# A change to a kernel

A Trainium2 kernel in raw Bass. Each change is traced through the code before it is run; then its result is given, and at the end why.

## The inputs

The reference program's inputs, by name, type and shape:

~~~text
x: float32 [1250, 512]
src: int32 [20000]
dst: int32 [20000]
edge_weight: float32 [20000]
node_vec1: float32 [1250, 1]
L0_gnn_W: float32 [512, 512]
L1_gnn_f_w1: float32 [64, 16]
L1_gnn_f_b1: float32 [16]
L1_gnn_f_w2: float32 [16, 16]
L1_gnn_f_b2: float32 [16]
L1_gnn_s1_w: float32 [4, 16, 512]
L1_gnn_s1_b: float32 [4, 512]
L1_gnn_b1_w: float32 [4, 16, 512]
L1_gnn_b1_b: float32 [4, 512]
L1_gnn_wq: float32 [4, 512, 512]
L1_gnn_bq: float32 [4, 512]
L1_gnn_wk: float32 [4, 512, 512]
L1_gnn_bk: float32 [4, 512]
L1_gnn_wv: float32 [4, 512, 512]
L1_gnn_bv: float32 [4, 512]
L1_gnn_wo: float32 [4, 512, 512]
L1_gnn_bo: float32 [4, 512]
L1_gnn_s2_w: float32 [4, 16, 512]
L1_gnn_s2_b: float32 [4, 512]
L1_gnn_b2_w: float32 [4, 16, 512]
L1_gnn_b2_b: float32 [4, 512]
L1_gnn_m_w1: float32 [4, 512, 512]
L1_gnn_m_b1: float32 [4, 512]
L1_gnn_m_w2: float32 [4, 512, 512]
L1_gnn_m_b2: float32 [4, 512]
L2_gnn_eps: float32 [1]
L2_gnn_W1: float32 [512, 512]
L2_gnn_b1: float32 [512]
L2_gnn_gamma1: float32 [512]
L2_gnn_beta1: float32 [512]
L2_gnn_W2: float32 [512, 512]
L2_gnn_b2: float32 [512]
L2_gnn_gamma2: float32 [512]
L2_gnn_beta2: float32 [512]
L3_gnn_Ws: float32 [8, 512, 64]
L3_gnn_Wb: float32 [8, 64]
L3_gnn_a_w: float32 [8, 128]
L3_gnn_a_b: float32 [8]
~~~

## The kernel

This version passes the check below. Parts that the changes do not touch are left out, as marked.

~~~python
from contextlib import ExitStack
import numpy as np
import concourse.bass as bass
from concourse import mybir
ALU = mybir.AluOpType
ACT = mybir.ActivationFunctionType
AX = mybir.AxisListType
F32 = mybir.dt.float32
F32R = mybir.dt.float32r
BF16 = mybir.dt.bfloat16
F16 = mybir.dt.float16
I32 = mybir.dt.int32
NODES, DIM, EDGES = 1250, 512, 20000
TILE = 125
# ... lines 15 to 20 stand in the diff
CHUNKS = DIM // 128
BANK = 512
# ... lines 23 to 30 left out
def packer(nc, start):
    at = [start]
    def place(name, shape, dtype):
        size = int(np.prod(shape[1:])) * (2 if dtype in (BF16, F16) else 4)
        t = nc.alloc_sbuf_tensor_at(name, shape, dtype, offset=SBUF_BASE + at[0])
        at[0] += -(-size // 32) * 32
        return t
    return place
def edge_bands(nc, fx, psum, src, dst, weight, count_rows):
    with ExitStack() as ctx:
        def sem(name):
            return ctx.enter_context(nc.semaphore(name))
        place = packer(nc, WORK1)
# ... lines 44 to 46 left out
        cols = place("edge_columns", [128, 3, ETILES], F32)
        parts = place("weight_parts", [128, ETILES, 3], BF16)
# ... lines 49 to 56 stand in the diff
        ext = place("tile_extremes", [128, 2, 2], F32)
        ext_b = place("tile_extremes_spread", [128, 2, 2, BANDS], F32)
# ... lines 59 to 66 left out
        count_src, weight_src, ident, ones = fx.count_src, fx.weight_src, fx.ident, fx.ones
# ... lines 68 to 78 left out
        oh_free = sem("onehots_used")
# ... lines 80 to 93 left out
        def _(sp):
# ... lines 95 to 101 left out
            def store(i):
                for s in range(2):
                    b = 2 * i + s
                    sp.wait_ge(band_copied, b + 1)
                    sp.dma_start(count_rows[bass.ds(b * BAND, BAND), :], bands[0:BAND, s, :]).then_inc(stored[s], 16)
# ... lines 107 to 132 left out
        def _(dve):
# ... lines 134 to 149 left out
            for c, n in ((0, 128), (1, 32)):
                for e in range(2):
                    v.tensor_scalar(ext_b[0:n, e, c, :], ones[0:n, 0:BANDS], ext[0:n, e, c:c + 1], None,
                                    ALU.mult).then_inc(spread, 1)
# ... lines 154 to 186 left out
            step(v.tensor_tensor_scan(row[0:1, 4, :], row[0:1, 3, :], row[0:1, 2, :], 0.0, ALU.mult, ALU.add))
            step(v.tensor_tensor(row[0:1, 5, :], row[0:1, 4, :], row[0:1, 2, :], ALU.subtract))
            step(v.tensor_tensor(row[0:1, 2, :], row[0:1, 5, :], row[0:1, 0, :], ALU.subtract))
            step(v.tensor_scalar(row[0:1, 2, :], row[0:1, 2, :], float(PAIRS), None, ALU.add))
# ... lines 191 to 194 left out
            with dve.Fori(0, BANDS // 2) as i:
                begin = load(dve, 0, 2 * i)
                for s in range(2):
# ... lines 198 to 204 stand in the diff
                        dve.wait_ge(oh_free, n + 1)
                        v.tensor_tensor(plain, ids[0:TILE, bass.ds(b * BAND, BAND)].unsqueeze(1).broadcast_to([TILE, 2, BAND]),
                                        cols[0:TILE, 1, bass.ds(t, 2)].unsqueeze(2).broadcast_to([TILE, 2, BAND]),
                                        ALU.is_equal).then_inc(band_half, 1)
                        v.tensor_scalar(onehot[0:TILE, bass.ds(at, 1), 0, :], ids[0:TILE, 0:NODES],
                                        cols[0:TILE, 0, bass.ds(t, 1)], None, ALU.is_equal).then_inc(oh_ready, 1)
                        dve.wait_ge(band_half, n + 1)
                        v.tensor_tensor(
                            station[0:TILE, bass.ds(at, 1), :, 1:4, :].rearrange("p a q k j -> p (a q) k j"),
                            plain.unsqueeze(2).broadcast_to([TILE, 2, 3, BAND]),
                            parts[0:TILE, bass.ds(t, 2), :].unsqueeze(3).broadcast_to([TILE, 2, 3, BAND]),
                            ALU.mult).then_inc(oh_ready, 1)
                        v.tensor_scalar(onehot[0:TILE, bass.ds(at, 1), 1, :], ids[0:TILE, 0:NODES],
                                        cols[0:TILE, 0, bass.ds(t + 1, 1)], None, ALU.is_equal).then_inc(oh_ready, 1)
                    begin = end
        @block.tensor
        def _(pe):
# ... lines 222 to 233 left out
            for k in range(2):
                mm = pe.matmul(psum[0:1, 5 * BANK + 64 * k:5 * BANK + 64 * k + BANDS], span[0:BANDS, k:k + 1],
# ... lines 236 to 244 stand in the diff
                        mm = pe.matmul(region(s)[:, a:z], station[0:TILE, bass.ds(at, 1), q, :, :].rearrange("p a k j -> p (a k j)"),
                                       onehot[0:TILE, bass.ds(at, 1), q, a:z], start=start and q == 0, stop=True,
                                       skip_group_check=True)
                mm.then_inc(oh_free, 1)
            def turn_band(b, s, first):
                pe.wait_ge(band_copied, b + 1)
                for u in range(3):
                    if u >= 2 or not first:
                        pe.wait_ge(unturn, 3 * b + u - 1)
                    for j in range(4 * u, min(4 * u + 4, TILES)):
                        mm = pe.transpose(unit(s + u)[0:TILE, (j % 4) * 128:(j % 4) * 128 + 128],
                                          bands[:, s, j * TILE:(j + 1) * TILE], ident[:, :])
                    mm.then_inc(turn, 1)
            def pair_of(i, first_pair):
                begin = load(pe, 0, 2 * i)
                for s in range(2):
                    end = load(pe, 1, 2 * i + s)
# ... lines 262 to 264 left out
                    with pe.Fori(begin + 1, end) as n:
                        product(s, n, False)
                    begin = end
# ... lines 268 to 270 left out
            turn_band(BANDS - 1, 1, False)
# ... lines 272 to 279 stand in the diff
                    act.wait_ge(summed, 2 * b)
                for u in range(3):
                    act.wait_ge(turn, 3 * b + u + 1)
                    n = min(4, TILES - 4 * u)
                    view = unit(s + u)[0:TILE, 0:n * 128].rearrange("p (j k d) -> p j k d", k=4, d=BAND)
                    nc.scalar.activation(count_src[0:TILE, 4 * u:4 * u + n, bass.ds(b * BAND, BAND)], view[:, :, 0, :],
                                         ACT.Copy)
                    nc.scalar.activation(split[0:TILE, s, 4 * u:4 * u + n, :, :], view[:, :, 1:4, :],
                                         ACT.Copy).then_inc(unturn, 1)
            def pair_of(i, first_pair):
                for s in range(2):
                    b = 2 * i + s
                    end = load(act, 1, b)
                    if s == 1 or not first_pair:
                        copy_units(b - 1, 1 - s, not first_pair)
# ... lines 295 to 301 stand in the diff
                pair_of(i, False)
# ... lines 303 to 309 left out
WORK_AT = VALUES_AT + TILES * DIM * 4
# ... lines 311 to 314 left out
ROW_TAIL = 2 * CHUNKS * DIM * 4
PI = float(np.pi)
class Fixed:
    def __init__(self, nc):
        place = packer(nc, FIXED_AT)
        self.passed = nc.alloc_semaphore("waits_passed")
        self.ident = place("identity", [128, 128], F32)
        self.ones = place("all_ones", [128, 128], F32)
        self.eps = place("norm_eps", [128, 1], F32)
        self.tiny = place("log_floor", [128, 1], F32)
        self.stats = place("norm_stats", [128, 2, 6], F32)
# ... lines 326 to 331 stand in the diff
        self.nodes = packer(nc, WORK_AT)("nodes", [128, TILES, DIM], F32)
# ... lines 333 to 338 left out
def norm_stats(dve, fx, at, rows, own, own_value, var_ready):
    dve.bn_stats(fx.stats[0:TILE, at, :], rows).then_inc(own, 1)
    wait_apart(dve, fx, own, own_value)
    dve.bn_aggr(fx.moments[0:TILE, at, :], fx.stats[0:TILE, at, :]).then_inc(var_ready, 1)
def norm_std(nc, fx, at, std_ready):
    nc.scalar.activation(fx.std[0:TILE, at:at + 1], fx.moments[0:TILE, at, 1:2], ACT.Sqrt,
                         bias=fx.eps[0:TILE, :]).then_inc(std_ready, 1)
def norm_rows(dve, fx, at, out, rows, own, own_value):
    dve.reciprocal(fx.rstd[0:TILE, at:at + 1], fx.std[0:TILE, at:at + 1]).then_inc(own, 1)
    dve.wait_ge(own, own_value)
    return dve.tensor_scalar(out, rows, fx.moments[0:TILE, at, 0:1], fx.rstd[0:TILE, at:at + 1],
                             ALU.subtract, ALU.mult)
def log_counts(dve, counts, logs, scale, ready, own, steps):
    steps[0] += 1
    dve.tensor_scalar(logs, logs, scale, None, ALU.mult).then_inc(own, 1)
    dve.wait_ge(own, steps[0])
    steps[0] += 1
    dve.tensor_scalar(counts, counts, 0.0, MASKED, ALU.is_equal, ALU.mult).then_inc(own, 1)
    dve.wait_ge(own, steps[0])
    dve.tensor_tensor(counts, counts, logs, ALU.add).then_inc(ready, 1)
def first_layer(nc, fx, psum, x, w0, noise, f_w1, f_b1, f_w2, f_b2, bq, bk, b1, kept):
    with ExitStack() as ctx:
        def sem(name):
            return ctx.enter_context(nc.semaphore(name))
        place = packer(nc, TURNED_AT + TILES * WIDE * 4)
        sum_t = place("edge_sums_turned", [128, CHUNKS, NODES], F32)
        w_sb = place("first_weight", [128, CHUNKS, DIM], F32)
        place = packer(nc, VALUES_AT)
# ... lines 367 to 371 left out
        place = packer(nc, HEADW_AT)
# ... lines 373 to 397 left out
        std_ready = sem("std_ready")
        rstd_own = sem("rstd_step")
        normed = sem("nodes_normed")
# ... lines 401 to 474 left out
        def _(act):
# ... lines 476 to 478 left out
            nc.scalar.activation(inner[:, :], psum[0:COND, 3 * BANK:3 * BANK + NODES], ACT.Silu,
                                 bias=fb1[:, :]).then_inc(inner_ready, 1)
            act.wait_ge(cond_prod, 1)
            nc.scalar.activation(plain[:, :], psum[0:96, 0:NODES], ACT.Identity, bias=fb2[:, :]).then_inc(cond_ready, 1)
            for t in range(TILES):
                if t >= 2:
                    act.wait_ge(log_ready, t - 1)
                nc.scalar.activation(logs[0:TILE, t % 2, :], fx.count_src[0:TILE, t, 0:NODES], ACT.Ln,
                                     bias=fx.tiny[0:TILE, :]).then_inc(log_plain, 1)
# ... lines 488 to 530 left out
def second_layer(nc, fx, psum, spill, wq, wk, wv, wo, m1, m2, bv, bo, b2, s1, sb1, t1, tb1, s2, sb2, t2, tb2):
    with ExitStack() as ctx:
        def sem(name):
            return ctx.enter_context(nc.semaphore(name))
        place = packer(nc, TURNED_AT)
        y_h = place("turned_high", [128, CHUNKS, NODES], F32R)
        y_l = place("turned_low", [128, CHUNKS, NODES], F32R)
        place = packer(nc, SLOT_A_AT)
        wa = [place(f"slot_a_{p}", [128, CHUNKS, DIM], F32R) for p in ("high", "low")]
        row_a = place("slot_a_bias_row", [128, DIM], F32)
        attended = packer(nc, SLOT_A_AT)("attended_turned", [128, HEADS1, NODES], F32)
        place = packer(nc, SLOT_B_AT)
        wb = [place(f"slot_b_{p}", [128, CHUNKS, DIM], F32R) for p in ("high", "low")]
        row_b = place("slot_b_bias_row", [128, DIM], F32)
        place = packer(nc, SLOT_B_AT)
        qk = [[place(f"{w}_{p}", [128, NODES], F32R) for p in ("high", "low")] for w in ("queries", "keys")]
        place = packer(nc, VALUES_AT)
        v_h = place("values_high", [128, TILES, DIM], BF16)
        v_l = place("values_low", [128, TILES, DIM], BF16)
        hidden = packer(nc, VALUES_AT)("hidden_rows", [128, 2, CHUNKS, 250], F32)
        place = packer(nc, WORK_AT + TILES * DIM * 4)
        xn = place("normed_rows", [128, 2, DIM], F32)
        yr = place("conditioned_rows", [128, 2, DIM], F32)
        vf = place("value_rows", [128, 2, DIM], F32)
        place = packer(nc, WORK_AT)
# ... lines 556 to 561 left out
        place = packer(nc, CONDS_AT + 5024)
        sw = place("condition_weight_parts", [96, 2, DIM], F32R)
        raw = place("condition_weights", [32, 2, DIM], F32)
        stage = place("weight_stage", [128, 2, DIM], F32)
        pair_y = (y_h, y_l)
        def sem(name):
            return ctx.enter_context(nc.semaphore("L1_" + name))
        raw_loaded = sem("raw_loaded")
        conds_ready = sem("conds_ready")
        cond_own = sem("cond_own")
        stage_w0 = sem("stage_w0")
        stage_w1 = sem("stage_w1")
        split_high = sem("split_high")
        w_ready = sem("w_ready")
        bv_loaded = sem("bv_loaded")
        bo_loaded = sem("bo_loaded")
        b2_loaded = sem("b2_loaded")
        x_spilled = sem("x_spilled")
        x_back = sem("x_back")
        mod_ready = sem("mod_ready")
        stats_own = sem("stats_own")
# ... lines 583 to 588 stand in the diff
        y_low = sem("y_low")
        v_prod = sem("v_prod")
        v_sum = sem("v_sum")
        v_high = sem("v_high")
        v_low = sem("v_low")
        proj_prod = sem("proj_prod")
        proj_high = sem("proj_high")
# ... lines 596 to 625 left out
        def bank(n):
            return psum[:, n * BANK:(n + 1) * BANK]
# ... lines 628 to 633 left out
        def row_scores(dve, scores, i, T, scale):
            p = fx.peak[0:TILE, i % 2]
            dve.tensor_tensor_reduce(prob[0:TILE, i % 2, :], scores, fx.count_src[0:TILE, i, 0:NODES], scale, MASKED,
                                     ALU.add, ALU.max, p[:, 0:1]).then_inc(scored, 1)
            dve.wait_ge(scored, T + 1)
            dve.tensor_scalar(p[:, 1:2], p[:, 0:1], MASKED * 1e-5, -1.0, ALU.max, ALU.mult).then_inc(peaked, 1)
        def row_mass(dve, i, T):
# ... lines 641 to 644 left out
            dve.reciprocal(m[:, 2:3], m[:, 1:2]).then_inc(inverted, 1)
        block = ctx.enter_context(nc.Block())
        @block.sync
        def _(sp):
# ... lines 649 to 652 left out
            def rows_of(w, b, c):
                return w[bass.ds(b, 1), c * 128:(c + 1) * 128, :].rearrange("a p n -> (a p) n")
            def head_of(w, b, h):
                return w[bass.ds(b, 1), :, h * HDIM1:(h + 1) * HDIM1].rearrange("a (c p) n -> p (a c) n", p=128)
            def condition(b, mats, ph):
                if ph == 1:
                    sp.wait_ge(conds_ready, 2 * b + 1)
                for k, (w, bias) in enumerate(mats):
                    sp.dma_start(raw[0:COND, k, :], w[bass.ds(b, 1)].rearrange("a c n -> (a c) n")).then_inc(raw_loaded, 16)
                    sp.dma_start(raw[COND:COND + 1, k, :], bias[bass.ds(b, 1), :]).then_inc(raw_loaded, 16)
            def bias_row(out, v, b, done):
                sp.dma_start(out[:, :], v[bass.ds(b, 1), :].broadcast_to([128, DIM])).then_inc(done, 16)
            sp.wait_ge(w_ready, 2)
            with sp.Fori(0, LAYERS1) as b:
                condition(b, ((s1, sb1), (t1, tb1)), 0)
                for i in range(4):
                    weight(b, i, rows_of(wv, b, i))
                bias_row(row_b, bv, b, bv_loaded)
                for i in (0, 1):
                    weight(b, 4 + i, head_of((wq, wk)[i], b, 0))
                sp.wait_ge(y_ready, 20 * b + 10)
                sp.dma_start(spill.rearrange("(t p) d -> p t d", p=TILE), fx.nodes[0:TILE]).then_inc(x_spilled, 16)
                for i in range(2, 8):
                    weight(b, 4 + i, head_of((wq, wk)[i % 2], b, i // 2))
                    if i == 3:
                        condition(b, ((s2, sb2), (t2, tb2)), 1)
                for i in (0, 1):
                    weight(b, 12 + i, rows_of(wo, b, i))
                sp.wait_ge(qk_done, 40 * b + 40)
                bias_row(row_b, bo, b, bo_loaded)
                sp.wait_ge(o_done, 20 * b + 20)
                sp.wait_ge(x_spilled, 16 * b + 16)
                sp.dma_start(fx.nodes[0:TILE], spill.rearrange("(t p) d -> p t d", p=TILE)).then_inc(x_back, 16)
                for i in (2, 3):
                    weight(b, 12 + i, rows_of(wo, b, i))
                for i in (0, 1):
                    weight(b, 16 + i, rows_of(m1, b, i))
                sp.wait_ge(att_low, 4 * b + 4)
                bias_row(row_a, b2, b, b2_loaded)
                for i in (2, 3):
                    weight(b, 16 + i, rows_of(m1, b, i))
                for i in range(4):
                    weight(b, 20 + i, rows_of(m2, b, i))
        @block.gpsimd
        def _(pool):
            def split(b, i, high, low):
# ... lines 699 to 704 left out
                nc.gpsimd.tensor_tensor(low, st, high.bitcast(F32), ALU.subtract).then_inc(w_ready, 1)
            def condition(b, ph):
                wait_apart(pool, fx, raw_loaded, 64 * (2 * b + ph + 1))
                nc.gpsimd.tensor_copy(sw[64:96], raw[:, :, :]).then_inc(cond_own, 1)
                wait_apart(pool, fx, cond_own, 4 * b + 2 * ph + 1)
                nc.gpsimd.tensor_copy(sw[0:32], raw[:, :, :]).then_inc(cond_own, 1)
                pool.wait_ge(cond_own, 4 * b + 2 * ph + 2)
                nc.gpsimd.tensor_tensor(sw[32:64], raw[:, :, :], sw[0:32].bitcast(F32), ALU.subtract).then_inc(conds_ready, 1)
                pool.wait_ge(conds_ready, 2 * b + ph + 1)
# ... lines 714 to 716 left out
            with pool.Fori(0, LAYERS1) as b:
                condition(b, 0)
                for i in range(4):
# ... lines 720 to 729 stand in the diff
                        if h > 0 or j >= 2:
                            pool.wait_ge(rows_prod, T - 1)
                        wait_apart(pool, fx, inverted, T + 1)
                        nc.gpsimd.tensor_scalar(mass_diag[0:TILE, j % 2, :], fx.ident[0:TILE, 0:TILE],
                                                fx.mass[0:TILE, j, 2:3], None, ALU.mult).then_inc(diagonal, 1)
# ... lines 735 to 740 left out
                        pool.wait_ge(diagonal, 40 * b + 20)
                        condition(b, 1)
                pool.wait_ge(qk_done, 40 * b + 40)
                for i in range(4):
                    split(b, 12 + i, wb[0][:, i, :], wb[1][:, i, :])
                pool.wait_ge(bo_loaded, 16 * b + 16)
                pool.wait_ge(x_back, 16 * b + 16)
                for t in range(TILES):
                    nc.gpsimd.tensor_tensor(fx.nodes[0:TILE, t, :], fx.nodes[0:TILE, t, :], row_b[0:TILE, :],
                                            ALU.add).then_inc(x_biased, 1)
                pool.wait_ge(att_low, 4 * b + 4)
                for i in range(4):
                    split(b, 16 + i, wa[0][:, i, :], wa[1][:, i, :])
                pool.wait_ge(o_prod, 10 * b + 10)
                for i in range(4):
                    split(b, 20 + i, wb[0][:, i, :], wb[1][:, i, :])
                pool.wait_ge(b2_loaded, 16 * b + 16)
                for t in range(TILES):
                    pool.wait_ge(y_ready, 20 * b + 10 + t + 1)
                    nc.gpsimd.tensor_tensor(fx.nodes[0:TILE, t, :], fx.nodes[0:TILE, t, :], row_a[0:TILE, :],
                                            ALU.add).then_inc(x2_biased, 1)
                pool.wait_ge(x2_biased, 10 * b + 10)
                pool.wait_ge(h_prod, 20 * b + 20)
        @block.tensor
        def _(pe):
            def modulation(b, ph, t):
                pe.wait_ge(conds_ready, 2 * b + ph + 1)
                if t >= 2:
                    pe.wait_ge(y_ready, 20 * b + 10 * ph + t - 1)
                for k in range(2):
                    mm = pe.matmul(bank(4 * (t % 2) + k)[0:TILE], fx.cond[:, cols(t)], sw[:, k, :], start=True, stop=True)
                mm.then_inc(mod_ready, 1)
            def turn_rows(b, ph, t):
                pe.wait_ge(y_ready, 20 * b + 10 * ph + t + 1)
                if t >= 2:
                    pe.wait_ge(y_low, 20 * b + 10 * ph + t - 1)
                for c in range(CHUNKS):
                    mm = pe.transpose(bank(4 * (t % 2) + 2)[:, c * TILE:(c + 1) * TILE], yr[0:TILE, t % 2, c * 128:(c + 1) * 128],
                                      fx.ident[0:TILE, 0:TILE])
                mm.then_inc(y_turned, 1)
            def rows_product(t, n, weights):
                for c in range(CHUNKS):
                    mm = three(pe, bank(n)[0:TILE], [p[:, c, cols(t)] for p in pair_y], [p[:, c, :] for p in weights],
                               c == 0, c == CHUNKS - 1)
# ... lines 785 to 802 stand in the diff
                        pe.wait_ge(v_sum, 10 * b + 10)
                    else:
                        pe.wait_ge(pt_low, 120 * b + 30 * h)
                        pe.wait_ge(rows_copied, 20 * b + 5 * h)
                    for c in range(6):
# ... lines 808 to 815 left out
                    for i in range(LAG_STEPS):
# ... lines 817 to 849 left out
                        if 2 <= i <= TILES + 1:
# ... lines 851 to 855 left out
                            pe.matmul(bank(6)[:, cols(j % 2)],
                                      fx.ones[0:TILE, :], mass_diag[0:TILE, j % 2, :], start=True, stop=True,
                                      skip_group_check=True).then_inc(rows_prod, 1)
                pe.wait_ge(att_low, 4 * b + 4)
# ... lines 860 to 873 stand in the diff
                    if n >= 2:
# ... lines 875 to 889 left out
        def _(act):
            def turned_high(b, ph, t):
                act.wait_ge(y_turned, 20 * b + 10 * ph + t + 1)
                nc.scalar.activation(y_h[:, :, cols(t)], bank(4 * (t % 2) + 2)[:, 0:4 * TILE].rearrange("p (c n) -> p c n", c=4),
                                     ACT.Copy).then_inc(y_high, 1)
# ... lines 895 to 908 stand in the diff
                act.wait_ge(x_spilled, 16 * b + 16)
                for h in range(HEADS1):
                    for c in range(6):
                        w, (a, z) = c // 3, ((0, 500), (500, 1000), (1000, NODES))[c % 3]
                        wait_apart(act, fx, proj_prod, 24 * b + 6 * h + c + 1)
                        nc.scalar.activation(qk[w][0][:, a:z], bank(6 + c % 2)[:, 0:z - a], ACT.Identity,
                                             bias=fx.qkb[:, w, bass.ds(HEADS1 * b + h, 1)]).then_inc(proj_high, 1)
                    for i in range(LAG_STEPS):
                        T = 40 * b + 10 * h + i
                        if 1 <= i <= TILES:
                            j = i - 1
                            for u in range(3):
# ... lines 921 to 923 left out
                                nc.scalar.activation(dst, src, ACT.Copy).then_inc(pt_high, 1)
                        if i < TILES:
                            act.wait_ge(peaked, T + 1)
                            nc.scalar.activation(prob[0:TILE, i % 2, :], prob[0:TILE, i % 2, :], ACT.Exp,
                                                 bias=fx.peak[0:TILE, i % 2, 1:2],
                                                 accum_out=fx.mass[0:TILE, i, 0:1]).then_inc(exped, 1)
                        if i >= 3 and i % 2 == 1:
                            g = (i - 3) // 2
                            act.wait_ge(rows_prod, 40 * b + 10 * h + 2 * g + 2)
                            if h > 0 or g >= 2:
# ... lines 934 to 944 stand in the diff
                    for j in range(CHUNKS):
                        wait_apart(act, fx, h_prod, 20 * b + 4 * n + j + 1)
                        nc.scalar.activation(hidden[:, n % 2, j, :], bank(4 * (n % 2) + j)[:, 0:250], ACT.Relu,
                                             bias=fx.qkb[:, 2, bass.ds(CHUNKS * b + j, 1)]).then_inc(h_rows, 1)
        @block.vector
        def _(dve):
# ... lines 951 to 968 stand in the diff
                dve.wait_ge(y_high, 20 * b + 10 * ph + t + 1)
                dve.tensor_tensor(y_l[:, :, cols(t)], bank(4 * (t % 2) + 2)[:, 0:4 * TILE].rearrange("p (c n) -> p c n", c=4),
                                  y_h[:, :, cols(t)].bitcast(F32), ALU.subtract).then_inc(y_low, 1)
            dve.memset(fx.peak[0:1, 0, 0:1], 0.0).then_inc(x_done, TILES)
            with dve.Fori(0, LAYERS1) as b:
# ... lines 974 to 993 stand in the diff
                        w, (a, z) = c // 3, ((0, 500), (500, 1000), (1000, NODES))[c % 3]
                        dve.wait_ge(proj_high, 24 * b + 6 * h + c + 1)
                        dve.scalar_tensor_tensor(qk[w][1][:, a:z], bank(6 + c % 2)[:, 0:z - a],
                                                 fx.qkb[:, w, bass.ds(HEADS1 * b + h, 1)], qk[w][0][:, a:z].bitcast(F32),
                                                 ALU.add, ALU.subtract).then_inc(proj_low, 1)
                    for i in range(LAG_STEPS):
# ... lines 1000 to 1005 left out
                        if 1 <= i <= TILES:
                            row_mass(dve, i - 1, T - 1)
                            j = i - 1
                            for u in range(3):
# ... lines 1010 to 1013 left out
                                dve.tensor_tensor(dst, src, high, ALU.subtract).then_inc(pt_low, 1)
                        if i >= 4 and i % 2 == 0:
# ... lines 1016 to 1018 left out
                            dve.tensor_tensor(attended[:, h, 250 * g:250 * g + 250],
                                              bank(5)[:, 0:250], mass_rows[:, g % 2, :],
                                              ALU.mult).then_inc(o_done, 1)
                dve.wait_ge(o_done, 20 * b + 20)
                for c in range(CHUNKS):
                    dve.tensor_copy(y_h[:, c, :], attended[:, c, :]).then_inc(att_high, 1)
                for c in range(CHUNKS):
# ... lines 1026 to 1032 stand in the diff
                        dve.tensor_tensor(fx.nodes[0:TILE, i, :], bank(4 * (i % 2) + 3)[0:TILE], fx.nodes[0:TILE, i, :],
# ... lines 1034 to 1043 stand in the diff
                    dve.tensor_copy(y_h[:, :, at], hidden[:, n % 2]).then_inc(h_high, 1)
                    dve.wait_ge(h_high, 5 * b + n + 1)
                    dve.tensor_tensor(y_l[:, :, at], hidden[:, n % 2], y_h[:, :, at].bitcast(F32),
                                      ALU.subtract).then_inc(h_low, 1)
                for t in range(TILES):
                    dve.wait_ge(m_prod, 10 * b + t + 1)
                    dve.wait_ge(x2_biased, 10 * b + t + 1)
                    dve.tensor_tensor(fx.nodes[0:TILE, t, :], bank(4 + t % 4)[0:TILE], fx.nodes[0:TILE, t, :],
                                      ALU.add).then_inc(x_done, 1)
def third_layer(nc, fx, psum, kept, count_rows, eps, w1, b1, g1, be1, w2, b2, g2, be2):
    with ExitStack() as ctx:
        def sem(name):
            return ctx.enter_context(nc.semaphore("L2_" + name))
        before = packer(nc, VALUES_AT)("layer_input", [128, TILES, DIM], F32)
        counts = packer(nc, LOGS_AT)("counts_by_target", [128, TILES, WIDE], F32)
        place = packer(nc, TURNED_AT)
        plane = [place(f"batch_plane_{k}", [128, CHUNKS, NODES], F32) for k in range(2)]
        place = packer(nc, SLOT_A_AT)
# ... lines 1062 to 1066 left out
        moments = place("batch_moments", [128, 2, 2], F32)
# ... lines 1068 to 1070 left out
        std_ready, rstd_own, normed = sem("std_ready"), sem("rstd_step"), sem("nodes_normed")
# ... lines 1072 to 1077 left out
        def bank(n):
            return psum[:, n * BANK:(n + 1) * BANK]
        block = ctx.enter_context(nc.Block())
        @block.sync
        def _(sp):
# ... lines 1083 to 1085 left out
            sp.dma_start(factor[:, 0:1], eps.rearrange("(a b) -> a b", a=1).broadcast_to([128, 1])).then_inc(w_loaded, 16)
# ... lines 1087 to 1092 left out
        def _(dve):
            dve.wait_ge(in_loaded, 16)
            for i in range(TILES + 1):
                if i < TILES:
                    row = fx.nodes[0:TILE, i, :]
                    dve.tensor_tensor(row, row, before[0:TILE, i, :], ALU.add).then_inc(joined, 1)
# ... lines 1099 to 1110 left out
            for t in range(TILES):
                at = counts[0:TILE, t, t * TILE:(t + 1) * TILE]
                dve.tensor_tensor(at, at, diagonal[0:TILE, :], ALU.add).then_inc(diag_ready, 1)
            for n in range(2 * CHUNKS):
                k, j = n // CHUNKS, n % CHUNKS
                u = plane[1 - k][:, j, :]
                at = n % 2
# ... lines 1118 to 1143 left out
        def _(act):
# ... lines 1145 to 1151 left out
            def apply(n):
# ... lines 1153 to 1157 left out
                nc.scalar.activation(u, u, (ACT.Relu, ACT.Identity)[k], bias=affine[:, n % 2, 3:4],
                                     scale=affine[:, n % 2, 2:3]).then_inc(applied, 1)
            for n in range(2 * CHUNKS):
                k, j = n // CHUNKS, n % CHUNKS
                act.wait_ge(prod, CHUNKS + n + 1)
                nc.scalar.activation(plane[1 - k][:, j, :], region(n), ACT.Identity,
                                     bias=lanes[:, 3 * k, j:j + 1]).then_inc(copied, 1)
# ... lines 1165 to 1203 left out
def fourth_layer(nc, fx, psum, count_rows, ws, wb, a_w, a_b, out):
    with ExitStack() as ctx:
        def sem(name):
            return ctx.enter_context(nc.semaphore("L3_" + name))
        logs = packer(nc, LOGS_AT)("log_counts_by_target", [128, TILES, WIDE], F32)
        place = packer(nc, TURNED_AT)
# ... lines 1210 to 1213 left out
        after = WORK_AT + TILES * DIM * 4
        place = packer(nc, after)
# ... lines 1216 to 1221 left out
        place = packer(nc, after)
# ... lines 1223 to 1226 left out
        place = packer(nc, after)
        w_sb = place("projection_weights", [128, CHUNKS, DIM], F32)
        row_b = place("projection_bias_row", [128, DIM], F32)
# ... lines 1230 to 1235 left out
        prod, copied, v_prod, v_sum = sem("products"), sem("products_copied"), sem("value_products"), sem("values_summed")
        v_high, v_low, r_prod, r_sum, r_ready = (sem("values_high"), sem("values_low"), sem("target_products"),
# ... lines 1238 to 1242 left out
        stat_own, var_ready, std_ready = sem("stats_step"), sem("variance_ready"), sem("std_ready")
        rstd_own, normed = sem("rstd_step"), sem("normed")
        def region(c):
            return psum[:, (c % 2) * 3 * BANK:(c % 2) * 3 * BANK + NODES]
        def bank(n):
            return psum[:, n * BANK:(n + 1) * BANK]
# ... lines 1249 to 1277 left out
        def _(pool):
# ... lines 1279 to 1284 left out
            with pool.Fori(0, HEADS3) as h:
                for j in range(TILES):
                    pool.wait_ge(summed, 10 * h + j + 1)
                    at = fx.nodes[0:TILE, j, bass.ds(h * HDIM3, HDIM3)]
# ... lines 1289 to 1354 left out
        def _(act):
            act.wait_ge(counted, 16)
            act.wait_ge(loaded, ALL)
            def log(t):
                if t >= 2:
                    act.wait_ge(log_ready, t - 1)
                nc.scalar.activation(plain[0:TILE, t % 2, :], logs[0:TILE, t, 0:NODES], ACT.Ln,
                                     bias=fx.tiny[0:TILE, :]).then_inc(log_plain, 1)
# ... lines 1363 to 1380 left out
            with act.Fori(0, HEADS3) as h:
                for i in range(LAG):
# ... lines 1383 to 1389 left out
                    if i < TILES:
                        act.wait_ge(peaked, T + 1)
                        nc.scalar.activation(prob[0:TILE, i % 2, :], prob[0:TILE, i % 2, :], ACT.Exp,
                                             bias=fx.peak[0:TILE, i % 2, 1:2], accum_out=fx.mass[0:TILE, i, 0:1]).then_inc(exped, 1)
# ... lines 1394 to 1484 left out
    fx = Fixed(nc)
    psum = nc.alloc_psum_tensor("psum", [128, 8 * BANK], F32)
# ... lines 1487 to 1516 left out
~~~

## The check

Each version is built for the chip and then run in the instruction-level simulator with its race detector on. The run must end, and the outputs must be finite and agree with the reference within bounds. A version can fail by a data race, a semaphore race, a deadlock, NaN or inf, wrong values, a read of memory that it has not written, or a refusal by the build. The simulator fills memory that was never written with NaN and refuses most reads of bytes that still belong to an earlier tile. The race detector takes semaphore waits and drains, with what follows from them, as order. Queue order serves between TensorE's matmuls and transposes, except in the row-tile case below; on another engine it does not order a compute instruction's write after an earlier compute instruction's read, whatever the distance. It also counts as data races, when nothing orders them, two engines on one PSUM bank and 32-partition quadrant, reads included; two matmuls from different row tiles of one tiling mode into one bank and quadrant; and two Pool instructions in which different Q7 cores both read or both write the same 16 partitions, the cores being counted from each operand's start partition. A wait on an engine's compute instruction covers its earlier compute instructions. Most reads of SBUF or PSUM bytes last written under another tensor's name are refused, padding included.

## Change 1, to the kernel above

~~~diff
--- before.py
+++ after.py
@@ -15,6 +15,7 @@
 TILES = NODES // TILE
 ETILES = EDGES // TILE
 PAIRS = ETILES // 2
+SETS = 2
 BAND = 32
 BANDS = -(-NODES // BAND)
 WIDE = BANDS * BAND
@@ -49,8 +50,8 @@
         rest = place("weight_rest", [128, 2, ETILES], F32)
         ids_i = place("node_ids_int", [128, WIDE], I32)
         ids = place("node_ids", [128, WIDE], F16)
-        onehot = place("onehot_source", [128, 2, 2, NODES], BF16)
-        station = place("onehot_band", [128, 2, 2, 4, BAND], BF16)
+        onehot = place("onehot_source", [128, SETS, 2, NODES], BF16)
+        station = place("onehot_band", [128, SETS, 2, 4, BAND], BF16)
         bands = place("band_products", [128, 2, NODES], F32)
         split = place("band_weight_parts", [128, 2, TILES, 3, BAND], F32)
         pair = place("band_weight_pair", [128, 2, TILES, BAND], F32)
@@ -198,7 +199,7 @@
                     b = 2 * i + s
                     end, skew = load(dve, 1, b), load(dve, 2, b)
                     with dve.Fori(begin, end) as n:
-                        at = n % 2
+                        at = n % SETS
                         t = 2 * nc.s_assert_within(n + PAIRS - skew, 0, PAIRS - 1,
                                                    skip_runtime_bounds_check_because="n runs over the pairs of the band")
                         plain = station[0:TILE, bass.ds(at, 1), :, 0, :].rearrange("p a q j -> p (a q) j")
@@ -236,9 +237,9 @@
                                ident[0:BANDS, 0:BANDS], start=True, stop=True)
                 mm.then_inc(spanned, 1)
             pe.wait_ge(ready, 1)
-            pe.wait_ge(oh_free, 2)
+            pe.wait_ge(oh_free, SETS)
             def product(s, n, start):
-                at = n % 2
+                at = n % SETS
                 for q in range(2):
                     pe.wait_ge(oh_ready, 3 * n + 2 + q)
                     for a, z in CUTS:
@@ -272,8 +273,8 @@
         @block.scalar
         def _(act):
             act.wait_ge(consts, 3)
-            for k in range(2):
-                nc.scalar.activation(bands[0:1, k, 0:1], ones[0:1, 0:1], ACT.Copy).then_inc(oh_free, 1)
+            for k in range(SETS):
+                nc.scalar.activation(bands[0:1, 0, k:k + 1], ones[0:1, 0:1], ACT.Copy).then_inc(oh_free, 1)
             act.wait_ge(ready, 1)
             def copy_units(b, s, wait_sums):
                 if wait_sums:
@@ -295,7 +296,7 @@
                     if not first_pair:
                         act.wait_ge(stored[s], 16 * i)
                         act.wait_ge(turn, 3 * b - 3)
-                    act.wait_ge(oh_free, end + 2)
+                    act.wait_ge(oh_free, end + SETS)
                     nc.scalar.activation(bands[:, s, :], region(s), ACT.Copy).then_inc(band_copied, 1)
             pair_of(0, True)
             with act.Fori(1, BANDS // 2) as i:
@@ -326,6 +327,7 @@
         self.moments = place("norm_moments", [128, 2, 2], F32)
         self.std = place("norm_std", [128, 2], F32)
         self.rstd = place("norm_rstd", [128, 2], F32)
+        self.shift = place("norm_shift", [128, 2], F32)
         self.qkb = place("head_biases", [128, 3, LAYERS1 * HEADS1], F32)
         self.peak = place("row_peaks", [128, 2, 2], F32)
         self.mass = place("row_masses", [128, TILES, 3], F32)
@@ -583,6 +585,9 @@
         var_ready = sem("var_ready")
         std_ready = sem("std_ready")
         finish_own = sem("finish_own")
+        rstd_own = sem("rstd_own")
+        shift_ready = sem("norm_shift_ready")
+        xn_ready = sem("normed_rows_ready")
         y_ready = sem("y_ready")
         y_turned = sem("y_turned")
         y_high = sem("y_high")
@@ -720,10 +725,19 @@
                     split(b, i, wa[0][:, i, :], wa[1][:, i, :])
                 for i in (0, 1):
                     split(b, 4 + i, hw[:, 0, i], hw[:, 1, i])
-                for t in range(TILES):
-                    pool.wait_ge(v_high, 10 * b + t + 1)
-                    nc.gpsimd.tensor_tensor(v_l[0:TILE, t, :], vf[0:TILE, t % 2, :], v_h[0:TILE, t, :],
-                                            ALU.subtract).then_inc(v_low, 1)
+                pool.wait_ge(bv_loaded, 16 * b + 16)
+                for i in range(TILES + 1):
+                    if i < TILES:
+                        if i >= 2:
+                            pool.wait_ge(v_low, 10 * b + i - 1)
+                        pool.wait_ge(v_prod, 10 * b + i + 1)
+                        nc.gpsimd.tensor_tensor(vf[0:TILE, i % 2, :], bank(4 * (i % 2) + 3)[0:TILE], row_b[0:TILE, :],
+                                                ALU.add).then_inc(v_sum, 1)
+                    if i >= 1:
+                        t = i - 1
+                        pool.wait_ge(v_high, 10 * b + t + 1)
+                        nc.gpsimd.tensor_tensor(v_l[0:TILE, t, :], vf[0:TILE, t % 2, :], v_h[0:TILE, t, :],
+                                                ALU.subtract).then_inc(v_low, 1)
                 for h in range(HEADS1):
                     for j in range(TILES):
                         T = 40 * b + 10 * h + j
@@ -785,18 +799,18 @@
                 return mm
             with pe.Fori(0, LAYERS1) as b:
                 pe.wait_ge(x_done, 10 * b + 10)
-                for i in range(TILES + 2):
-                    if i < TILES:
-                        modulation(b, 0, i)
-                    if 1 <= i <= TILES:
-                        turn_rows(b, 0, i - 1)
-                    if i >= 2:
-                        t = i - 2
+                for i in range(1, TILES + 4):
+                    if i >= 4:
+                        t = i - 4
                         pe.wait_ge(w_ready, 24 * b + 4 + 2)
                         pe.wait_ge(y_low, 20 * b + t + 1)
                         if t >= 2:
                             pe.wait_ge(v_sum, 10 * b + t - 1)
                         rows_product(t, 4 * (t % 2) + 3, wa).then_inc(v_prod, 1)
+                    if 2 <= i <= TILES + 1:
+                        turn_rows(b, 0, i - 2)
+                    if i <= TILES:
+                        modulation(b, 0, i - 1)
                 for h in range(HEADS1):
                     pe.wait_ge(w_ready, 24 * b + 6 + 2 * h + 2)
                     if h == 0:
@@ -860,14 +874,15 @@
                 pe.wait_ge(pt_low, 120 * b + 120)
                 pe.wait_ge(o_done, 20 * b + 20)
                 pe.wait_ge(w_ready, 24 * b + 16 + 2)
-                for i in range(TILES + 1):
+                for i in range(TILES + 2):
                     if i < TILES:
                         if i >= 2:
                             pe.wait_ge(residual, 10 * b + i - 1)
                         rows_product(i, 4 * (i % 2) + 3, wb).then_inc(o_prod, 1)
-                        modulation(b, 1, i)
-                    if i >= 1:
-                        turn_rows(b, 1, i - 1)
+                    if i >= 2:
+                        turn_rows(b, 1, i - 2)
+                    if 1 <= i <= TILES:
+                        modulation(b, 1, i - 1)
                 pe.wait_ge(w_ready, 24 * b + 20 + 2)
                 pe.wait_ge(y_low, 20 * b + 20)
                 for n in range(GROUPS):
@@ -895,14 +910,21 @@
             def std(b, ph, t):
                 act.wait_ge(var_ready, 20 * b + 10 * ph + t + 1)
                 norm_std(nc, fx, t % 2, std_ready)
+            def normed(b, ph, t):
+                act.wait_ge(shift_ready, 20 * b + 10 * ph + t + 1)
+                nc.scalar.activation(xn[0:TILE, t % 2, :], fx.nodes[0:TILE, t, :], ACT.Identity,
+                                     bias=fx.shift[0:TILE, t % 2:t % 2 + 1],
+                                     scale=fx.rstd[0:TILE, t % 2:t % 2 + 1]).then_inc(xn_ready, 1)
             with act.Fori(0, LAYERS1) as b:
-                for i in range(TILES + 3):
+                for i in range(TILES + 4):
                     if i < TILES:
                         std(b, 0, i)
                     if 1 <= i <= TILES:
-                        turned_high(b, 0, i - 1)
-                    if i >= 3:
-                        t = i - 3
+                        normed(b, 0, i - 1)
+                    if 2 <= i <= TILES + 1:
+                        turned_high(b, 0, i - 2)
+                    if i >= 4:
+                        t = i - 4
                         act.wait_ge(v_sum, 10 * b + t + 1)
                         nc.scalar.activation(v_h[0:TILE, t, :], vf[0:TILE, t % 2, :], ACT.Copy).then_inc(v_high, 1)
                 act.wait_ge(v_low, 10 * b + 10)
@@ -934,11 +956,13 @@
                                 act.wait_ge(o_done, 20 * b + 5 * h + g - 1)
                             nc.scalar.activation(mass_rows[:, g % 2, :], bank(6)[:, 0:250],
                                                  ACT.Copy).then_inc(rows_copied, 1)
-                for i in range(TILES + 1):
+                for i in range(TILES + 2):
                     if i < TILES:
                         std(b, 1, i)
-                    if i >= 1:
-                        turned_high(b, 1, i - 1)
+                    if 1 <= i <= TILES:
+                        normed(b, 1, i - 1)
+                    if i >= 2:
+                        turned_high(b, 1, i - 2)
                 for n in range(GROUPS):
                     if n >= 2:
                         act.wait_ge(h_low, 5 * b + n - 1)
@@ -951,18 +975,23 @@
             def stats(b, ph, t):
                 L = 20 * b + 10 * ph + t
                 norm_stats(dve, fx, t % 2, fx.nodes[0:TILE, t, :], stats_own, L + 1, var_ready)
+            def scale(b, ph, t):
+                L = 20 * b + 10 * ph + t
+                k = slice(t % 2, t % 2 + 1)
+                dve.wait_ge(std_ready, L + 1)
+                dve.reciprocal(fx.rstd[0:TILE, k], fx.std[0:TILE, k]).then_inc(rstd_own, 1)
+                dve.wait_ge(rstd_own, L + 1)
+                dve.scalar_tensor_tensor(fx.shift[0:TILE, k], fx.moments[0:TILE, t % 2, 0:1], -1.0, fx.rstd[0:TILE, k],
+                                         ALU.mult, ALU.mult).then_inc(shift_ready, 1)
             def finish(b, ph, t):
                 L = 20 * b + 10 * ph + t
-                dve.wait_ge(std_ready, L + 1)
+                dve.wait_ge(xn_ready, L + 1)
                 if t >= 2:
                     dve.wait_ge(y_turned, L - 1)
-                norm_rows(dve, fx, t % 2, xn[0:TILE, t % 2, :], fx.nodes[0:TILE, t, :], finish_own, 3 * L + 1)\
-                    .then_inc(finish_own, 1)
                 dve.wait_ge(mod_ready, L + 1)
-                dve.wait_ge(finish_own, 3 * L + 2)
                 dve.scalar_tensor_tensor(yr[0:TILE, t % 2, :], bank(4 * (t % 2))[0:TILE], 1.0, xn[0:TILE, t % 2, :],
                                          ALU.add, ALU.mult).then_inc(finish_own, 1)
-                dve.wait_ge(finish_own, 3 * L + 3)
+                dve.wait_ge(finish_own, L + 1)
                 dve.tensor_tensor(yr[0:TILE, t % 2, :], yr[0:TILE, t % 2, :], bank(4 * (t % 2) + 1)[0:TILE],
                                   ALU.add).then_inc(y_ready, 1)
             def turned_low(b, ph, t):
@@ -974,20 +1003,13 @@
                 dve.wait_ge(x_done, 10 * b + 10)
                 for i in range(TILES + 3):
                     if 2 <= i <= TILES + 1:
-                        turned_low(b, 0, i - 2)
+                        finish(b, 0, i - 2)
                     if i < TILES:
                         stats(b, 0, i)
                     if 1 <= i <= TILES:
-                        finish(b, 0, i - 1)
+                        scale(b, 0, i - 1)
                     if i >= 3:
-                        t = i - 3
-                        dve.wait_ge(v_prod, 10 * b + t + 1)
-                        if t == 0:
-                            dve.wait_ge(bv_loaded, 16 * b + 16)
-                        if t >= 2:
-                            dve.wait_ge(v_low, 10 * b + t - 1)
-                        dve.tensor_tensor(vf[0:TILE, t % 2, :], bank(4 * (t % 2) + 3)[0:TILE], row_b[0:TILE, :],
-                                          ALU.add).then_inc(v_sum, 1)
+                        turned_low(b, 0, i - 3)
                 dve.wait_ge(x_spilled, 16 * b + 16)
                 for h in range(HEADS1):
                     for c in range(6):
@@ -1026,7 +1048,9 @@
                     dve.wait_ge(att_high, 4 * b + c + 1)
                     dve.tensor_tensor(y_l[:, c, :], attended[:, c, :], y_h[:, c, :].bitcast(F32),
                                       ALU.subtract).then_inc(att_low, 1)
-                for i in range(TILES + 2):
+                for i in range(TILES + 3):
+                    if 2 <= i <= TILES + 1:
+                        finish(b, 1, i - 2)
                     if i < TILES:
                         dve.wait_ge(o_prod, 10 * b + i + 1)
                         dve.wait_ge(x_biased, 10 * b + i + 1)
@@ -1034,10 +1058,10 @@
                                           ALU.add).then_inc(residual, 1)
                         dve.wait_ge(residual, 10 * b + i + 1)
                         stats(b, 1, i)
-                    if i >= 2:
-                        turned_low(b, 1, i - 2)
                     if 1 <= i <= TILES:
-                        finish(b, 1, i - 1)
+                        scale(b, 1, i - 1)
+                    if i >= 3:
+                        turned_low(b, 1, i - 3)
                 for n in range(GROUPS):
                     dve.wait_ge(h_rows, 20 * b + 4 * n + 4)
                     at = slice(250 * n, 250 * n + 250)
~~~

### Trace

1. Hunks in order.
- `SETS = 2` is new. `onehot`, `station`, `at = n % SETS` and the `oh_free` counts use it.
- The ACT priming writes `bands[0:1, 0, k:k + 1]` instead of `bands[0:1, k, 0:1]`.
- `fx.shift` `[128, 2]` F32 is added to the fixed area.
- Semaphores `rstd_own`, `shift_ready` and `xn_ready` are added in the second layer.
- Pool: the add that makes `vf` (banks 3 and 7, `row_b`, `v_sum`) moves here, interleaved with the `v_l` subtraction.
- PE: both norm loops are re-skewed (`modulation`, `turn_rows`, `rows_product`).
- ACT: `normed` writes `xn`, and both loops grow by one trip.
- DVE: `scale` is new, `finish` shrinks, and the `vf` add is removed with its waits on `v_prod`, `bv_loaded` and `v_low`.

2. `SETS`. With `SETS = 2`, the shapes `[128, SETS, 2, NODES]`, the wait `pe.wait_ge(oh_free, SETS)` and the wait `act.wait_ge(oh_free, end + SETS)` have the old values. The DVE wait `dve.wait_ge(oh_free, n + 1)` is unchanged: n=0 needs 1, n=1 needs 2, and n=2 needs the first `product`. Nothing changes in value.

3. Priming. k=0 writes `bands[0,0,0]` and k=1 writes `bands[0,0,1]`, both from ACT. Is the later `bands[:, s, :]` copy ordered after them? It follows `act.wait_ge(oh_free, end + SETS)`, which counts both priming increments. Closed.

4. `fx.shift` takes 32 bytes after packing (2 × 4 = 8, rounded up). Lines 333 to 338 and the value of `WORK_AT` are not shown, so the total cannot be formed. The growth is small.

5. Phase 0 on DVE, b=0. i=0: `stats(0)`. i=1: `stats(1)`, `scale(0)`. i=2: `finish(0)`, `stats(2)`, `scale(1)`. i=3: `finish(1)`, `stats(3)`, `scale(2)`, `turned_low(0)`. Does `stats(2)` overwrite `moments` slot 0 while the `shift` computation of `scale(0)` still reads it? `finish(0)` comes first and waits `dve.wait_ge(xn_ready, L + 1)`. The ACT instruction behind that count waited for `shift_ready` 1, which the reader of `moments` posted. Ordered.

6. Slots of `std`, `rstd` and `shift`. ACT's `std(2)` rewrites `std` slot 0 after `var_ready` 3, which follows `dve.wait_ge(rstd_own, L + 1)` of `scale(0)`. `scale(2)` at i=3 rewrites `rstd` and `shift` slot 0 after `xn_ready` 1, so `normed(0)` has read them. `xn` slot 0 is rewritten by `normed(2)` after `shift_ready` 3, posted after the `finish_own` 1 wait of `finish(0)` had covered its read. All three hold, and `shift` is written before its first read.

7. Does the re-skewed PE loop stall? i=1: `modulation(0)`. i=2: `turn_rows(0)` needs `y_ready` 1, and `finish(0)` needs `mod_ready` 1, which is done; then `modulation(1)`. i=3: `turn_rows(1)`, then `modulation(2)`, needing `y_ready` 1. i=4: `rows_product(0)` needs `y_low` 1. `turned_low(0)` at DVE i=3 follows `finish(1)`, which from PE needs only `mod_ready` 2. A middle trip, i=7: `rows_product(3)` needs `y_low` 4; DVE i=6 gives it after `finish(4)`, needing `mod_ready` 5 from PE i=5. Last, i=13: `rows_product(9)` needs `y_low` 10, from DVE i=12. ACT runs i=0 to 13, with `turned_high(9)` at i=11 and `v_h` for t=9 at i=13. No cycle appears.

8. `finish_own` now rises once per tile: L=0 waits 1, L=10 (phase 1) waits 11, and L=20 waits 21. The printed increments agree with this count.

9. The value path by counts. Pool i=0 waits `v_prod` 1, writes `vf` slot 0 and posts `v_sum` 1. i=1 writes slot 1, then waits `v_high` 1 and posts `v_low` 1. i=2 waits `v_low` 1 before rewriting slot 0; ACT's read is also covered, because `v_low` 1 followed `v_high` 1. Trip i=10 only subtracts t=9. The removed `bv_loaded` wait reappears as `pool.wait_ge(bv_loaded, 16 * b + 16)`. PE reuses bank 3 for t=2 after `v_sum` 1. The counts are sound.

10. Are the operands of the moved add legal? The line is `nc.gpsimd.tensor_tensor(vf[0:TILE, i % 2, :], bank(4 * (i % 2) + 3)[0:TILE], row_b[0:TILE, :], ALU.add)`. In this layer `def bank(n)` returns `psum[:, n * BANK:(n + 1) * BANK]`, and `psum` comes from `nc.alloc_psum_tensor("psum", [128, 8 * BANK], F32)`. The first input is therefore PSUM: bank 3 for i=0, bank 7 for i=1. The issuing engine is GpSimd. The Trainium skill's PSUM page says that GpSimd has no PSUM ports, for reading or writing, and that an operation of that engine with a PSUM operand fails the compiler back end's verifier.

11. Could a printed line make that operand SBUF? `bank` is defined at the head of `second_layer`, outside the Pool block, and PE writes the same region with `rows_product(t, 4 * (t % 2) + 3, wa)`, a matmul output that must be PSUM. The other printed Pool operations of this layer take SBUF operands, such as `fx.nodes`, `row_b`, `raw`, `sw`, `mass_diag`, `v_h`. Lines 699 to 704 are left out but cannot change what `bank` means. The instruction is emitted unconditionally, ten times in the loop body, so the refusal does not depend on a schedule.

12. Remaining operands. `normed` is an ACTIVATE with `[125, 1]` bias and scale pointers in SBUF, which is legal, and `ACT.Identity` is already used. `scale` uses `scalar_tensor_tensor` with an immediate -1.0 on SBUF data: -mean × rstd, so rstd·x + shift equals (x − mean)·rstd. `finish` reads one PSUM tensor per instruction, which VectorE allows.

13. Phase 1. DVE i=2 runs `finish(0)` before the `residual` of tile 2, and `stats(2)` follows. PE i=2 waits `residual` 1, runs `rows_product(2)`, then `turn_rows(0)` and `modulation(1)`. `finish(0)` needs `mod_ready` from PE i=1, already issued. No stall.

14. Weighing. The renaming, the norm rework and the new skews trace clean in the printed lines. The moved `vf` add gives GpSimd a PSUM input, which the hardware lacks a path for and the build verifies before any simulation. The forecast is a refusal by the build, ahead of any run-time fault.

Verdict before the run: the build refuses it (chance of passing: 3 in 100).

### Result

The version was refused by the build.

~~~text
ValueError: I-2250 (InstTensorTensor): ins[0], tensor 'psum', is in PSUM, which the Pool engine (nc.gpsimd) cannot read or write, and the compiler refuses it. Issue this instruction on nc.vector or nc.scalar, or give it a tensor in SBUF
  line 1538, in kernel: graph_network(nc, handles, out)
  line 1521, in graph_network: second_layer(nc, fx, psum, spill, l1("wq"), l1("wk"), l1("wv"), l1("wo"), l1("m_w1"), l1("m_w2"), l1("bv"), l1("bo"),
  line 701, in second_layer: @block.gpsimd
  line 734, in _: nc.gpsimd.tensor_tensor(vf[0:TILE, i % 2, :], bank(4 * (i % 2) + 3)[0:TILE], row_b[0:TILE, :],
~~~

## Trying a fix

Step 10 found it: `ins[0]`, tensor 'psum', of Pool instruction I-2250 is `bank(4 * (i % 2) + 3)` at line 734. The add needs an engine that reads PSUM; DVE can combine it with `row_b`, one trip behind `turned_low`, leaving Pool the SBUF subtraction.

~~~diff
--- before.py
+++ after.py
@@ -726,17 +726,8 @@
                 for i in (0, 1):
                     split(b, 4 + i, hw[:, 0, i], hw[:, 1, i])
-                pool.wait_ge(bv_loaded, 16 * b + 16)
-                for i in range(TILES + 1):
-                    if i < TILES:
-                        if i >= 2:
-                            pool.wait_ge(v_low, 10 * b + i - 1)
-                        pool.wait_ge(v_prod, 10 * b + i + 1)
-                        nc.gpsimd.tensor_tensor(vf[0:TILE, i % 2, :], bank(4 * (i % 2) + 3)[0:TILE], row_b[0:TILE, :],
-                                                ALU.add).then_inc(v_sum, 1)
-                    if i >= 1:
-                        t = i - 1
-                        pool.wait_ge(v_high, 10 * b + t + 1)
-                        nc.gpsimd.tensor_tensor(v_l[0:TILE, t, :], vf[0:TILE, t % 2, :], v_h[0:TILE, t, :],
-                                                ALU.subtract).then_inc(v_low, 1)
+                for t in range(TILES):
+                    pool.wait_ge(v_high, 10 * b + t + 1)
+                    nc.gpsimd.tensor_tensor(v_l[0:TILE, t, :], vf[0:TILE, t % 2, :], v_h[0:TILE, t, :],
+                                            ALU.subtract).then_inc(v_low, 1)
                 for h in range(HEADS1):
                     for j in range(TILES):
@@ -1002,5 +993,5 @@
             with dve.Fori(0, LAYERS1) as b:
                 dve.wait_ge(x_done, 10 * b + 10)
-                for i in range(TILES + 3):
+                for i in range(TILES + 4):
                     if 2 <= i <= TILES + 1:
                         finish(b, 0, i - 2)
@@ -1009,6 +1000,15 @@
                     if 1 <= i <= TILES:
                         scale(b, 0, i - 1)
-                    if i >= 3:
+                    if 3 <= i <= TILES + 2:
                         turned_low(b, 0, i - 3)
+                    if i >= 4:
+                        t = i - 4
+                        dve.wait_ge(v_prod, 10 * b + t + 1)
+                        if t == 0:
+                            dve.wait_ge(bv_loaded, 16 * b + 16)
+                        if t >= 2:
+                            dve.wait_ge(v_low, 10 * b + t - 1)
+                        dve.tensor_tensor(vf[0:TILE, t % 2, :], bank(4 * (t % 2) + 3)[0:TILE], row_b[0:TILE, :],
+                                          ALU.add).then_inc(v_sum, 1)
                 dve.wait_ge(x_spilled, 16 * b + 16)
                 for h in range(HEADS1):
~~~

VectorE may take one PSUM input, so the refusal should go. On DVE trip i the add waits for `rows_product(i - 4)`, which PE issues first on its trip i and whose `y_low` came on DVE trip i - 1; ACT then consumes `v_sum`. No cycle appears, and `v_low` still guards each `vf` slot. The risks left are the 32 bytes of `fx.shift` against unprinted offsets, and a race in the norm rework that the refusal hid. Chance of passing: 84 in 100.

The patched version stopped with an error in the simulator.

~~~text
RuntimeError: Attempt to wait on semaphore #118 L3_normed but uncleared and last updated by counts_stored_1
~~~

### A second try, on top of the first

The Pool refusal is gone; another fault that it hid now shows. The message says that a wait on semaphore #118 under the name `L3_normed` met a number last updated as `counts_stored_1` and never cleared. The first name belongs to `fourth_layer`, the second likely to `stored` in `edge_bands`. Semaphore numbers are handed on when a layer ends, and the change adds three: `rstd_own`, `shift_ready` and `xn_ready`. Likely numbers recycle in turn, so the extra ones push `normed`, on the last printed `sem` line of `fourth_layer`, onto a used number. A repair must need fewer numbers. Both `rstd_own` and `shift_ready` are raised only by DVE, in fixed alternation with `finish_own`, so that one semaphore can carry all three steps of a tile.

~~~diff
--- before.py
+++ after.py
@@ -586,6 +586,4 @@
         std_ready = sem("std_ready")
         finish_own = sem("finish_own")
-        rstd_own = sem("rstd_own")
-        shift_ready = sem("norm_shift_ready")
         xn_ready = sem("normed_rows_ready")
         y_ready = sem("y_ready")
@@ -903,5 +901,5 @@
                 norm_std(nc, fx, t % 2, std_ready)
             def normed(b, ph, t):
-                act.wait_ge(shift_ready, 20 * b + 10 * ph + t + 1)
+                act.wait_ge(finish_own, 60 * b + 30 * ph + 3 * t + 2)
                 nc.scalar.activation(xn[0:TILE, t % 2, :], fx.nodes[0:TILE, t, :], ACT.Identity,
                                      bias=fx.shift[0:TILE, t % 2:t % 2 + 1],
@@ -971,8 +969,8 @@
                 k = slice(t % 2, t % 2 + 1)
                 dve.wait_ge(std_ready, L + 1)
-                dve.reciprocal(fx.rstd[0:TILE, k], fx.std[0:TILE, k]).then_inc(rstd_own, 1)
-                dve.wait_ge(rstd_own, L + 1)
+                dve.reciprocal(fx.rstd[0:TILE, k], fx.std[0:TILE, k]).then_inc(finish_own, 1)
+                dve.wait_ge(finish_own, 3 * L + 1)
                 dve.scalar_tensor_tensor(fx.shift[0:TILE, k], fx.moments[0:TILE, t % 2, 0:1], -1.0, fx.rstd[0:TILE, k],
-                                         ALU.mult, ALU.mult).then_inc(shift_ready, 1)
+                                         ALU.mult, ALU.mult).then_inc(finish_own, 1)
             def finish(b, ph, t):
                 L = 20 * b + 10 * ph + t
@@ -983,5 +981,5 @@
                 dve.scalar_tensor_tensor(yr[0:TILE, t % 2, :], bank(4 * (t % 2))[0:TILE], 1.0, xn[0:TILE, t % 2, :],
                                          ALU.add, ALU.mult).then_inc(finish_own, 1)
-                dve.wait_ge(finish_own, L + 1)
+                dve.wait_ge(finish_own, 3 * L + 3)
                 dve.tensor_tensor(yr[0:TILE, t % 2, :], yr[0:TILE, t % 2, :], bank(4 * (t % 2) + 1)[0:TILE],
                                   ALU.add).then_inc(y_ready, 1)
~~~

For tile L, `scale` raises `finish_own` to 3L+1 and 3L+2, and `finish` to 3L+3 before the next `scale`; both phases keep that order. ACT waits for 3L+2, and the increment to 3L+3 follows that wait through `xn_ready`. The second layer now takes one more semaphore than the original instead of three. The overshoot is likely one number, but the allocation rule is not printed. Chance of passing: 77 in 100.

The patched version passed the check.

The run confirms the first repair and that two fewer semaphores suffice; the patched version was not run on a chip. The patch cures both faults for the check. It gives up the `vf` add on Pool, so DVE does it again. Recycling in turn and an overshoot of one are guesses at left-out lines, and "must need fewer numbers" overstates: clearing was untried. The patch clears no number; it only asks for fewer, so a semaphore added later could bring the second error back. `stats_own`, likewise raised by DVE, is another candidate for folding.

## Why change 1 failed

The deciding rule stands in the message and in the Trainium skill's PSUM page: GpSimd can neither read nor write PSUM, and the compiler refuses such an operand. Before the change the add was issued as `dve.tensor_tensor`, and VectorE may read PSUM. That engine protected it.

The refusal hid a second fault, which the simulator met once the kernel built. Its rule is that a semaphore number that an earlier part of the kernel has updated and left uncleared may not be waited on by its new owner. The layers draw on one shared stock of numbers, so a semaphore added in `second_layer` can shift what `fourth_layer` receives. The runs fit this: the kernel before the change passed, three more semaphores failed, and one more passed. How numbers are given out and cleared is not printed, so the exact margin stays unknown.

On a chip. The build refuses this version, so no program exists and nothing reaches a chip.

The trace in hindsight. The forecast was right. Step 10 decided it, and step 11 closed the escape that `bank` might mean SBUF. Step 4 could not form the space total because lines were left out; the patched version keeps `fx.shift` and passed, so that doubt is settled for the check. Step 1 listed the three new semaphores, but no step weighed them against the stock of numbers, and that is where the second fault lay.

The patched version keeps the `SETS` edit, `normed`, `scale` and the PE and ACT skews, and its pass agrees with steps 2, 3, 5, 6, 7, 12 and 13 as far as those lines go. It counts `finish_own` three to a tile, so step 8 describes a form that it does not have, and the waits on `rstd_own` and `shift_ready` in steps 5 and 6 ran in it as waits on `finish_own`. Step 9 counted the value path of the refused form, which was not run. No run tested these hunks one by one.

To carry over. When a change moves an elementwise instruction to GpSimd, resolve every operand, helper functions such as `bank` included, to its memory before counting semaphores; any PSUM operand there is refused. When it adds semaphores, weigh them against the numbers that later layers reuse.
